# A change to a kernel

A Trainium2 kernel in raw Bass for eight cores. Each change is traced through the code before it is run; then its result is given, and at the end why.

## The inputs

From the reference program:

~~~python
kernel_name = 'mk_seq_preln_d1_jaxref_1024_f5beac'
def setup_inputs(seed: int = 0):
    np.random.seed(seed)
    _w = jnp.asarray
    def _L0_attn_setup():
        import jax, jax.numpy as jnp
        import numpy as np
        HEADS = 16
        key = jax.random.key(seed)
        k0, k1, k2, k3 = jax.random.split(key, 4)
        B, S, E, D = (4, 2048, 1024, 64)
        return {'x': jax.random.normal(k0, (B, S, E), dtype=jnp.float32), 'Wq': jax.random.normal(k1, (E, D), dtype=jnp.float32) * E ** (-0.5), 'Wk': jax.random.normal(k2, (E, D), dtype=jnp.float32) * E ** (-0.5), 'Wv': jax.random.normal(k3, (E, D), dtype=jnp.float32) * E ** (-0.5)}
    _L0_attn_in = _L0_attn_setup()
    def _L0_ffn_setup():
        import jax, jax.numpy as jnp
        import numpy as np
        DIM = 1024
        def _reference_tuple_inner(x, W_r, W_k, W_v, mu_r, mu_k):
            B, T, C = x.shape
            x_prev = jnp.concatenate([jnp.zeros((B, 1, C), x.dtype), x[:, :-1, :]], axis=1)
            xr = mu_r * x + (1.0 - mu_r) * x_prev
            xk = mu_k * x + (1.0 - mu_k) * x_prev
            r = jax.nn.sigmoid(jnp.einsum('btc,dc->btd', xr, W_r))
            k = jnp.einsum('btc,dc->btd', xk, W_k)
            k_act = jnp.square(jax.nn.relu(k))
            out = r * jnp.einsum('btc,dc->btd', k_act, W_v)
            new_state = x[:, -1, :]
            return (out, new_state)
        key = jax.random.key(seed)
        ks = jax.random.split(key, 6)
        B, T, C = (8, 2048, DIM)
        x = jax.random.normal(ks[0], (B, T, C), dtype=jnp.float32)
        s = 1.0 / np.sqrt(C)
        W_r = jax.random.uniform(ks[1], (C, C), jnp.float32, -s, s)
        W_k = jax.random.uniform(ks[2], (C, C), jnp.float32, -s, s)
        W_v = jax.random.uniform(ks[3], (C, C), jnp.float32, -s, s)
        mu_r = jax.random.uniform(ks[4], (C,), jnp.float32)
        mu_k = jax.random.uniform(ks[5], (C,), jnp.float32)
        return {'x': x, 'W_r': W_r, 'W_k': W_k, 'W_v': W_v, 'mu_r': mu_r, 'mu_k': mu_k}
    _L0_ffn_in = _L0_ffn_setup()
    _d = {
        "L0_attn_x": _L0_attn_in["x"],
        "L0_attn_Wq": _L0_attn_in["Wq"],
        "L0_attn_Wk": _L0_attn_in["Wk"],
        "L0_attn_Wv": _L0_attn_in["Wv"],
        "L0_ffn_W_r": _L0_ffn_in["W_r"],
        "L0_ffn_W_k": _L0_ffn_in["W_k"],
        "L0_ffn_W_v": _L0_ffn_in["W_v"],
        "L0_ffn_mu_r": _L0_ffn_in["mu_r"],
        "L0_ffn_mu_k": _L0_ffn_in["mu_k"],
    }
    _x0 = _d["L0_attn_x"]
    _d["L0_attn_x"] = jax.random.normal(jax.random.fold_in(jax.random.key(seed), 1), (4, 4096, 1024), dtype=_x0.dtype)
    del _x0
    return _d
~~~

## The kernel

This version passes the check below. Parts that the changes do not touch are left out, as marked.

~~~python
import numpy as np
from contextlib import ExitStack
import concourse.bass as bass
import concourse.mybir as mybir
from concourse.bass_utils import run_bass_kernel_spmd
F32 = mybir.dt.float32
BF16 = mybir.dt.bfloat16
AF = mybir.ActivationFunctionType
ALU = mybir.AluOpType
AX = mybir.AxisListType
S = 4096
C = 1024
D = 64
CT = 8
KT = 32
TT = 32
TOWN = 16
EPS = 1e-5
RC = 1.0 / C
NPT = 16
NA = 12
NF2 = 20
NB = 64
FBLK = [1, 2, 3, 0]
LN2SEQ = [3] + list(range(4, 16)) + [0, 1, 2]
LN2OUT = list(range(16))
_PROGRAM_CACHE = {}
# ... lines 28 to 55 left out
def build_program():
    nc = bass.Bass("TRN2", target_bir_lowering=False)
    x_in = nc.dram_tensor("x_in", [S, C], F32, kind="ExternalInput").ap()
    wqk_in = nc.dram_tensor("wqk_in", [128, 8 * 128], F32, kind="ExternalInput").ap()
    wv_in = nc.dram_tensor("wv_in", [128, 8 * D], F32, kind="ExternalInput").ap()
    wr_in = nc.dram_tensor("wr_in", [128, 8 * C], F32, kind="ExternalInput").ap()
    wk_in = nc.dram_tensor("wk_in", [128, 8 * C], F32, kind="ExternalInput").ap()
    wv2_in = nc.dram_tensor("wv2_in", [128, 8 * C], F32, kind="ExternalInput").ap()
    mu_in = nc.dram_tensor("mu_in", [128, 16], F32, kind="ExternalInput").ap()
    xh_in = nc.dram_tensor("xh_in", [128, 8], F32, kind="ExternalInput").ap()
    hmask_in = nc.dram_tensor("hmask_in", [128, 1], F32, kind="ExternalInput").ap()
    idsw_in = nc.dram_tensor("idsw_in", [128, 256], F32, kind="ExternalInput").ap()
    y_out = nc.dram_tensor("y_out", [2048, C], F32, kind="ExternalOutput").ap()
    groups = unit_order()
    units = [u for g in groups for u in g]
    NU = len(units)
# ... lines 72 to 107 left out
    with ctx:
        idsw = e(nc.sbuf_tensor("idsw", [128, 256], BF16))
        mu = e(nc.sbuf_tensor("mu", [128, 16], F32))
        hmask = e(nc.sbuf_tensor("hmask", [128, 1], F32))
        xh = e(nc.sbuf_tensor("xh", [128, 8], F32))
        onesf = e(nc.sbuf_tensor("onesf", [128, 128], F32))
        mhalf = e(nc.sbuf_tensor("mhalf", [128, 2], F32))
        dumb = e(nc.sbuf_tensor("dumb", [128, 4], F32))
        bnst = e(nc.sbuf_tensor("bnst", [128, 4, 12], F32))
        ag = e(nc.sbuf_tensor("ag", [128, TT, 2], F32))
        nmean = e(nc.sbuf_tensor("nmean", [128, TT], F32))
        vpe = e(nc.sbuf_tensor("vpe", [128, TT], F32))
        rstd = e(nc.sbuf_tensor("rstd", [128, TT], F32))
        so = e(nc.sbuf_tensor("so", [128, TOWN], F32))
        sp = e(nc.sbuf_tensor("sp", [128, TOWN], F32))
        nmean2 = e(nc.sbuf_tensor("nmean2", [128, TOWN], F32))
        vpe2 = e(nc.sbuf_tensor("vpe2", [128, TOWN], F32))
        rstd2 = e(nc.sbuf_tensor("rstd2", [128, TOWN], F32))
        nmr2 = e(nc.sbuf_tensor("nmr2", [128, TOWN], F32))
        negm = e(nc.sbuf_tensor("negm", [128, KT], F32))
        ellp = e(nc.sbuf_tensor("ellp", [128, KT * 8], F32))
        ell = e(nc.sbuf_tensor("ell", [128, KT], F32))
        rell = e(nc.sbuf_tensor("rell", [128, KT], F32))
        hx = e(nc.sbuf_tensor("hx", [128, 16], F32))
        hs = e(nc.sbuf_tensor("hs", [128, 8], F32))
        hz = e(nc.sbuf_tensor("hz", [128, 8], F32))
        junkL = e(nc.sbuf_tensor("junkL", [128, 3, 1024 + KT], BF16))
        vs = e(nc.sbuf_tensor("vs", [128, KT * D], BF16))
        def opens(cms):
            return [cm.__enter__() for cm in cms]
        def closes(cms):
            for cm in reversed(cms):
                cm.__exit__(None, None, None)
        wqk_cm = [nc.sbuf_tensor("wqk", [128, 8, 128], BF16),
                  nc.sbuf_tensor("wv", [128, 8, D], BF16)]
        wqk, wv = opens(wqk_cm)
        closes(wqk_cm)
        xf_cm = [nc.sbuf_tensor("xf", [128, TOWN, D], F32)]
        xf, = [e(cm) for cm in xf_cm]
        p0_cm = [nc.sbuf_tensor("P0", [128, 16, 2048], BF16)]
        P0, = opens(p0_cm)
        closes(p0_cm)
        x1_cm = [nc.sbuf_tensor("x1", [128, TOWN, C], F32)]
        x1, = [e(cm) for cm in x1_cm]
        r1a_cm = [nc.sbuf_tensor("xst", [128, 8, C], F32),
                  nc.sbuf_tensor("zst", [128, 8, C], BF16),
                  nc.sbuf_tensor("zT", [128, 2, 8, 1024], BF16)]
        xst, zst, zT = opens(r1a_cm)
        closes(r1a_cm)
        r1b_cm = [nc.sbuf_tensor("wr", [128, 8, C], BF16),
                  nc.sbuf_tensor("wk", [128, 8, C], BF16),
                  nc.sbuf_tensor("wv2", [128, 8, C], BF16),
                  nc.sbuf_tensor("z1T", [128, 8, 1040], BF16)]
        wr, wk, wv2, z1T = [e(cm) for cm in r1b_cm]
        fold_cm = [nc.sbuf_tensor("fold", [128, 896], F32)]
        fold, = opens(fold_cm)
        closes(fold_cm)
        r1c_cm = [nc.sbuf_tensor("xr", [128, 8, 512], BF16),
                  nc.sbuf_tensor("z1", [128, 2, C], BF16),
                  nc.sbuf_tensor("z1k", [128, C], BF16),
                  nc.sbuf_tensor("fill1", [128, 448], F32)]
        xr, z1, z1k, _f1 = [e(cm) for cm in r1c_cm]
        r2a_cm = [nc.sbuf_tensor("qk1", [128, S], BF16),
                  nc.sbuf_tensor("qk2", [128, S], BF16),
                  nc.sbuf_tensor("Prot", [128, 4, 2048], BF16),
                  nc.sbuf_tensor("junk", [128, 3, 1024], BF16),
                  nc.sbuf_tensor("vT", [128, 2, 512], BF16),
                  nc.sbuf_tensor("v_sb", [128, 4, 2, 4, D], BF16)]
        qk1, qk2, Prot, junk, vT, v_sb = opens(r2a_cm)
        closes(r2a_cm)
        r2b_cm = [nc.sbuf_tensor("dxk", [128, 2, 8, 512], BF16),
                  nc.sbuf_tensor("rr", [128, 4, C], BF16),
                  nc.sbuf_tensor("ka", [128, 8, 512], BF16),
                  nc.sbuf_tensor("tmp", [128, C], F32),
                  nc.sbuf_tensor("out_tok", [128, TOWN, D], F32),
                  nc.sbuf_tensor("rl", [128, 2, 1024], BF16)]
        dxk, rr, ka, tmp, out_tok, rl = [e(cm) for cm in r2b_cm]
        w8 = tmp[:, 0:512].rearrange("p (a d) -> p a d", d=D)
        od8 = tmp[:, 512:1024].rearrange("p (a d) -> p a d", d=D)
        F = [e(nc.psum_tensor(f"F{i}", [128, 1024], F32)) for i in range(2)]
        tx_cm = [nc.psum_tensor(f"tx{i}", [128, 8, 128], BF16) for i in range(2)]
        tx = opens(tx_cm)
        closes(tx_cm)
        F.append(e(nc.psum_tensor("F2", [128, 1024], F32)))
        tb_cm = [nc.psum_tensor(f"tb{i}", [128, 8, 128], BF16) for i in range(2)]
        tb = opens(tb_cm)
        closes(tb_cm)
        tf_cm = [nc.psum_tensor(f"tf{i}", [128, 512], F32) for i in range(2)]
        tf = opens(tf_cm)
        closes(tf_cm)
        acc = e(nc.psum_tensor("acc", [128, TOWN, D], F32))
        sem = lambda name: e(nc.semaphore(name))
        D_ID = sem("D_ID")
        D_WQK = sem("D_WQK")
        D_WV = sem("D_WV")
        D_C = sem("D_C")
        D_X = [sem(f"D_X{s}") for s in range(8)]
        D_ZT = [sem(f"D_ZT{s}") for s in range(8)]
        D_R = [sem(f"D_R{t}") for t in range(TOWN)]
        D_WR = sem("D_WR")
        D_WK = sem("D_WK")
        D_WV2 = sem("D_WV2")
        D_T2 = [sem(f"D_T2{i}") for i in range(2)]
        D_Y = sem("D_Y")
        V_C = sem("V_C")
        V_ST = sem("V_ST")
        G_ST = sem("G_ST")
        G_Z = sem("G_Z")
        P_T = sem("P_T")
        A_T = sem("A_T")
        V_T = sem("V_T")
        P_QK = sem("P_QK")
        V_QK = sem("V_QK")
        P_SW = sem("P_SW")
        V_SW = sem("V_SW")
        P_V = sem("P_V")
        V_V = sem("V_V")
        P_VT = sem("P_VT")
        V_VT = sem("V_VT")
        P_MX = sem("P_MX")
        V_MX = sem("V_MX")
        P_S = sem("P_S")
        A_EXP = sem("A_EXP")
        V_VS = sem("V_VS")
        P_O = sem("P_O")
        A_TOK = sem("A_TOK")
        G_XF = sem("G_XF")
# ... lines 235 to 237 left out
        V_NM = sem("V_NM")
        A_SD = sem("A_SD")
# ... lines 240 to 244 left out
        V_D = sem("V_D")
        V_XR = sem("V_XR")
        V_XK = sem("V_XK")
        P_R = sem("P_R")
        A_SIG = sem("A_SIG")
        P_K = sem("P_K")
        A_RL = sem("A_RL")
        A_KA = sem("A_KA")
        P_F = sem("P_F")
        V_TMP = sem("V_TMP")
        V_Y = sem("V_Y")
        P_H = sem("P_H")
        V_H = sem("V_H")
        G_H = sem("G_H")
        block = e(nc.Block())
        def own_p(kt):
            return P0[:, kt, :] if kt < 16 else Prot[:, kt % 4, :]
        zt_n = lambda i: 16 * ((i - NPT) // 8 + 1)
        def vkt(kt):
            return v_sb[:, kt // 8, (kt // 4) % 2, kt % 4, :]
        c_blk = lambda q: 16 + 512 * (FBLK[q] % 2)
        xr_n = lambda q, j: 8 + j if q == 0 else 2 * q + 10 + j // 2
        xk_n = lambda q: 8 + q
        LN2GRP = [(3, 8), (8, 16), (0, 3)]
        ln2_grp = lambda t_: 0 if 3 <= t_ < 8 else 1 if t_ >= 8 else 2
        x1_n = lambda q, j: 2 + 4 * q + j
        NP2 = 3
        X1SEQ = [1, 0, 2, 3, 4]
        vx1_n = lambda s: (X1SEQ.index(s) if s < 5 else s) + 1
        FSEQ = []
        for q in range(4):
            FSEQ += [(kind, q, i) for kind in "RKV" for i in range(4)]
        f_at = {p: i for i, p in enumerate(FSEQ)}
        f_unit = lambda *p: F[f_at[p] % 3]
        t2_n = lambda s: 16 * ((s - NP2) // 2 + 1)
        @block.sync
        def _(sy):
            def load_x(i):
                if i >= 8:
                    sy.wait_ge(G_Z, i - 7)
                sy.dma_start(out=xst[:, i % 8, :],
                             in_=x_in[i * 128:(i + 1) * 128, :]).then_inc(D_X[i % 8], 16)
            def turn_z(i):
                sc = i // 8
                sy.wait_ge(G_Z, i + 1)
                if i % 8 == 0:
                    sy.wait_ge(P_QK, 2 * (sc - 2) + 2)
                    sy.wait_ge(P_V, 2 * (sc - 2) + 2)
                sy.dma_start_transpose(
                    out=zT[:, sc % 2, :, (i % 8) * 128:(i % 8 + 1) * 128],
                    in_=zst[:, i % 8, :]).then_inc(D_ZT[i % 8], 16)
# ... lines 296 to 303 left out
            for i in range(26, TT):
                load_x(i)
            sy.dma_start(out=mu[:, :], in_=mu_in).then_inc(D_C, 16)
            sy.dma_start(out=hmask[:, :], in_=hmask_in).then_inc(D_C, 16)
            sy.dma_start(out=xh[:, :], in_=xh_in).then_inc(D_C, 16)
            for i in range(24, TT):
                turn_z(i)
            for t_ in range(TOWN):
                sy.wait_ge(P_O, out_pos[t_] + 1)
                sy.dma_start(out=x1[:, t_, :],
                             in_=x_in[t_ * 128:(t_ + 1) * 128, :]).then_inc(D_R[t_], 16)
            for s in range(NP2, 5):
                c0 = 16 + 128 * (LN2SEQ[s] % 8)
                sy.wait_ge(A_Z1, s + 1)
                sy.dma_start_transpose(out=z1T[:, :, c0:c0 + 128],
                                       in_=z1[:, s % 2, :]).then_inc(D_T2[s % 2], 16)
            for q in range(4):
                if q < 3:
                    for j in range(4):
                        s = x1_n(q + 1, j) - 1
                        t_ = LN2SEQ[s] if s < 16 else 3
                        c0 = 16 + 128 * (t_ % 8)
                        if s < 16:
                            sy.wait_ge(A_Z1, s + 1)
                        else:
                            sy.wait_ge(D_T2[s % 2], t2_n(s - 2))
                        if q >= 1:
                            sy.wait_ge(V_XK, xk_n(q - 1))
                        sy.dma_start_transpose(
                            out=z1T[:, :, c0:c0 + 128],
                            in_=z1[:, s % 2, :] if s < 16 else z1k[:, :]
                            ).then_inc(D_T2[s % 2], 16)
                for j in range(4):
                    t_ = 4 * FBLK[q] + j
                    for h in range(2 if 4 * q + j == 15 else 1):
                        cs = slice(512 * h, 512 * h + 512) if 4 * q + j == 15 else slice(0, C)
                        sy.wait_ge(V_Y, 4 * q + j + 1 + h)
                        sy.dma_start(out=y_out[t_ * 128:(t_ + 1) * 128, cs],
                                     in_=x1[:, t_, cs]).then_inc(D_Y, 16)
            sy.wait_ge(D_Y, 16 * (TOWN + 1))
        @block.gpsimd
        def _(g):
            g.dma_start(out=idsw[:, :], in_=idsw_in).then_inc(D_ID, 16)
            g.wait_ge(D_X[1], 16)
            g.dma_start(out=wqk[:, :, :].rearrange("p a b -> p (a b)"),
                        in_=wqk_in).then_inc(D_WQK, 16)
            g.wait_ge(V_C, 2)
            def scale(a, w, n):
                g.wait_ge(V_ST, 3 * (a + w))
                g.tensor_scalar(nmean[:, a:a + w], ag[:, a:a + w, 0], -1.0, None,
                                ALU.mult).then_inc(G_ST, 1)
                g.tensor_scalar(vpe[:, a:a + w], ag[:, a:a + w, 1], EPS, None,
                                ALU.add).then_inc(G_ST, 1)
                g.wait_ge(G_ST, 3 * n + 2)
                g.tensor_tensor(rstd[:, a:a + w], vpe[:, a:a + w],
                                bass.AP(mhalf, 0, [[2, 128], [0, w]]),
                                ALU.pow).then_inc(G_ST, 1)
                g.wait_ge(G_ST, 3 * n + 3)
            def apply(i):
                if NPT <= i - 8:
                    g.wait_ge(D_ZT[i % 8], zt_n(i - 8))
                elif i >= 8:
                    g.wait_ge(P_T, i - 7)
                g.tensor_scalar(zst[:, i % 8, :], xst[:, i % 8, :],
                                nmean[:, i:i + 1], rstd[:, i:i + 1],
                                ALU.add, ALU.mult).then_inc(G_Z, 1)
# ... lines 370 to 379 left out
            g.dma_start(out=wr[:, :, :].rearrange("p a b -> p (a b)"),
                        in_=wr_in).then_inc(D_WR, 16)
            for t_ in range(TOWN):
                g.wait_ge(D_R[t_], 16)
                n = 4 * t_
# ... lines 385 to 398 left out
                if t_ == 8:
                    g.dma_start(out=wv2[:, :, :].rearrange("p a b -> p (a b)"),
                                in_=wv2_in).then_inc(D_WV2, 16)
            for i in (1, 2):
# ... lines 403 to 414 left out
        def _(v):
# ... lines 416 to 418 left out
            def stats_a(i):
                v.wait_ge(D_X[i % 8], 16 * (i // 8 + 1))
                v.bn_stats(bnst[:, i % 4, 0:6], xst[:, i % 8, 0:512]).then_inc(V_ST, 1)
            def stats_b(i):
                v.bn_stats(bnst[:, i % 4, 6:12], xst[:, i % 8, 512:1024]).then_inc(V_ST, 1)
                v.wait_ge(V_ST, 3 * i + 2)
                v.bn_aggr(ag[:, i, :], bnst[:, i % 4, :]).then_inc(V_ST, 1)
            def stats(i):
                stats_a(i)
                stats_b(i)
            def t_evac(i):
                v.wait_ge(P_T, i + 1)
                v.tensor_copy(zT[:, i // 8, :, (i % 8) * 128:(i % 8 + 1) * 128],
                              tx[i % 2][:, :, :]).then_inc(V_T, 1)
            def qk_evac(n):
                v.wait_ge(P_QK, n + 1)
                v.tensor_copy(qk1[:, n * 512:(n + 1) * 512], tf[0][:, :]).then_inc(V_QK, 1)
            def sw_evac(n):
                v.wait_ge(P_SW, n + 1)
                v.tensor_copy(qk2[:, n * 512:(n + 1) * 512], tf[1][:, :]).then_inc(V_SW, 1)
            def v_evac(sc):
                v.wait_ge(P_V, 2 * sc + 2)
                v.tensor_copy(vT[:, sc % 2, :], tf[1][:, :]).then_inc(V_V, 1)
            def vt_evac(sc):
                v.wait_ge(P_VT, sc + 1)
                v.tensor_copy(v_sb[:, sc, :, :, :],
                              tb[1][:, 0:4, :].rearrange("p m (h d) -> p h m d", d=D)
                              ).then_inc(V_VT, 1)
            def mx(n):
                v.wait_ge(P_MX, n + 1)
                v.reduce_max(negm[:, 4 * n:4 * n + 4],
                             tf[0][:, :].rearrange("p (a b) -> p a b", b=128),
                             axis=AX.X, negate=True).then_inc(V_MX, 1)
            for i in range(9):
                stats(i)
# ... lines 454 to 517 left out
            for kt in range(KT):
# ... lines 519 to 524 left out
                v.tensor_scalar(vs[:, kt * D:(kt + 1) * D], vkt(kt),
                                rell[:, kt:kt + 1], None, ALU.mult).then_inc(V_VS, 1)
            def ln2_x1(s):
                t_ = LN2SEQ[s]
                v.wait_ge(D_R[t_], 16)
                v.wait_ge(G_XF, 4 * t_ + 4)
                v.tensor_tensor(
                    x1[:, t_, :], x1[:, t_, :],
                    bass.AP(out_tok, t_ * D, [[TOWN * D, 128], [0, 16], [1, D]]),
                    ALU.add).then_inc(V_X1, 1)
            def ln2_stats(i):
# ... lines 536 to 545 left out
                v.wait_ge(V_ST2, n + 1)
                v.scalar_tensor_tensor(od, bass.AP(so, a, [[TOWN, 128], [1, b - a], [0, D]]),
                                       -1.0 / D, o, ALU.mult, ALU.add).then_inc(V_ST2, 1)
                v.wait_ge(V_ST2, n + 3)
# ... lines 550 to 557 left out
            def ln2_shift(i):
                a, b = LN2GRP[i]
                if i == 0:
                    v.wait_ge(A_SD, 1)
                    v.reciprocal(rstd2[:, a:b], vpe2[:, a:b]).then_inc(R_ST2, 1)
                v.wait_ge(V_ST2, 7 * i + 7)
                v.wait_ge(R_ST2, i + 1)
                v.tensor_tensor(nmr2[:, a:b], nmean2[:, a:b], rstd2[:, a:b],
                                ALU.mult).then_inc(V_NM, 1)
            def mix_d(c0, w, o, q, n_d):
                v.tensor_tensor(dxk[:, q % 2, :, o:o + w], z1T[:, :, c0:c0 + w],
                                z1T[:, :, c0 - 1:c0 + w - 1], ALU.subtract).then_inc(V_D, 1)
                v.wait_ge(V_D, n_d)
            def mix_r(c0, w, o, q):
                for ct in range(CT):
                    ins = v.scalar_tensor_tensor(
                        xr[:, ct, o:o + w], dxk[:, q % 2, ct, o:o + w], mu[:, ct:ct + 1],
                        z1T[:, ct, c0 - 1:c0 + w - 1], ALU.mult, ALU.add)
                    if ct == CT - 1 or q == 0 and o == 0:
                        ins.then_inc(V_XR, 1)
            def mix_k(q):
                c0 = c_blk(q)
                v.wait_ge(V_XR, xr_n(q, 3))
                for ct in range(CT):
                    ins = v.scalar_tensor_tensor(
                        dxk[:, q % 2, ct, :], dxk[:, q % 2, ct, :], mu[:, 8 + ct:9 + ct],
                        z1T[:, ct, c0 - 1:c0 + 511], ALU.mult, ALU.add)
                    if ct == CT - 1 or q == 0:
                        ins.then_inc(V_XK, 1)
            def mix_half(q, h):
                c0 = c_blk(q) + 256 * h
                for s in (x1_n(q, 2 * h) - 1, x1_n(q, 2 * h + 1) - 1):
                    v.wait_ge(D_T2[s % 2], t2_n(s))
                mix_d(c0, 256, 256 * h, q, 3 + 2 * q + h)
                v.wait_ge(P_R, 4 * (q - 1) + 2 * h + 2)
                mix_r(c0, 256, 256 * h, q)
            def result(q, j):
                t_ = 4 * FBLK[q] + j
                v.wait_ge(P_F, 4 * q + j + 1)
                v.wait_ge(A_SIG, 4 * q + j + 1)
                if q or j:
                    v.wait_ge(V_Y, 4 * q + j)
                if 4 * q + j < 15:
                    v.tensor_tensor(tmp[:, :], f_unit("V", q, j)[:, :], rr[:, j, :],
                                    ALU.mult).then_inc(V_TMP, 1)
                    v.wait_ge(V_TMP, 4 * q + j + 1)
                    v.tensor_tensor(x1[:, t_, :], x1[:, t_, :], tmp[:, :],
                                    ALU.add).then_inc(V_Y, 1)
                else:
                    for h in range(2):
                        cs = slice(512 * h, 512 * h + 512)
                        v.wait_ge(P_F, 16 + h)
                        v.tensor_tensor(tmp[:, cs], f_unit("V", q, j)[:, cs], rr[:, j, cs],
                                        ALU.mult).then_inc(V_TMP, 1)
                        v.wait_ge(V_TMP, 16 + h)
                        v.tensor_tensor(x1[:, t_, cs], x1[:, t_, cs], tmp[:, cs],
                                        ALU.add).then_inc(V_Y, 1)
            v.wait_ge(A_TOK, 1)
            v.wait_ge(G_XF, 4 * TOWN)
            ln2_stats(0)
            ln2_x1(X1SEQ[0])
            ln2_shift(0)
            ln2_x1(X1SEQ[1])
            v.wait_ge(P_H, 2)
            v.tensor_copy(hs[:, 7:8], F[0][:, 0:1]).then_inc(V_H, 1)
            ln2_x1(X1SEQ[2])
            ln2_x1(X1SEQ[3])
            v.wait_ge(P_T2, 2)
            v.tensor_copy(z1T[:, :, c_blk(0) - 1:c_blk(0)],
                          tx[0][:, :, 127:128]).then_inc(V_T2, 1)
            v.wait_ge(D_C, 48)
            v.wait_ge(A_T2, 1)
            v.wait_ge(V_T2, 1)
            mix_d(c_blk(0), 128, 0, 0, 1)
            mix_r(c_blk(0), 128, 0, 0)
            v.wait_ge(A_T2, 2)
            mix_d(c_blk(0) + 128, 128, 128, 0, 2)
            mix_r(c_blk(0) + 128, 128, 128, 0)
            ln2_x1(X1SEQ[4])
            v.wait_ge(D_T2[1], t2_n(3))
            mix_d(c_blk(0) + 256, 128, 256, 0, 3)
            mix_r(c_blk(0) + 256, 128, 256, 0)
            v.wait_ge(D_T2[0], t2_n(4))
            mix_d(c_blk(0) + 384, 128, 384, 0, 4)
            mix_r(c_blk(0) + 384, 128, 384, 0)
            for q in range(4):
                mix_k(q)
                if q == 1:
                    v.wait_ge(P_H, 3)
                    v.wait_ge(V_H, 3)
                    v.reduce_sum(hs[:, 0:2],
                                 tf[1][:, 0:16].rearrange("p (a b) -> p a b", b=8),
                                 axis=AX.X).then_inc(V_H, 1)
                    v.wait_ge(V_H, 4)
# ... lines 652 to 659 left out
                if q == 0:
# ... lines 661 to 667 left out
                    ln2_stats(1)
                    ln2_x1(5)
                    ln2_x1(6)
                    ln2_shift(1)
                    ln2_x1(7)
                    ln2_x1(8)
                    ln2_stats(2)
                    ln2_shift(2)
                if q == 1:
                    for s in range(9, 13):
                        ln2_x1(s)
                if q == 2:
                    for s in range(13, 16):
                        ln2_x1(s)
                    v.wait_ge(G_H, 1)
                    v.tensor_scalar(hz[:, :], hx[:, 0:8], hs[:, 5:6], hs[:, 4:5],
                                    ALU.subtract, ALU.mult).then_inc(V_H, 1)
                    v.wait_ge(V_H, 8)
                    v.tensor_scalar(z1T[:, :, 15], hz[:, :], hmask[:, 0:1], None,
                                    ALU.mult).then_inc(V_H, 1)
                    v.wait_ge(V_H, 9)
                if q < 3:
                    if q == 0:
                        v.wait_ge(G_C0, 1)
                    if q >= 1:
                        v.wait_ge(P_K, 4 * q)
                    mix_half(q + 1, 0)
                    if q == 0:
                        result(q, 0)
                        result(q, 1)
                    mix_half(q + 1, 1)
                for j in range(0 if q else 2, 4):
                    result(q, j)
        @block.tensor
        def _(t):
            ident = idsw[:, 0:128]
            swap = idsw[:, 128:256]
            def T(i):
                t.wait_ge(G_Z, i + 1)
                if i - 2 >= NA:
                    t.wait_ge(V_T, i - 1 - NA)
                elif i >= 2:
                    t.wait_ge(A_T, i - 1)
                for ct in range(CT):
                    ins = t.transpose(tx[i % 2][:, ct, :],
                                      zst[:, i % 8, ct * 128:(ct + 1) * 128], ident)
                ins.then_inc(P_T, 1)
            def QK(n, a=0, b=CT):
                if n == 0:
                    t.wait_ge(D_WQK, 16)
                if n < 3:
                    t.wait_ge(A_T, 4 * n + 4)
                elif n < 4:
                    t.wait_ge(V_T, 4 * n + 4 - NA)
                else:
                    for i in range(4 * n, 4 * n + 4):
                        t.wait_ge(D_ZT[i % 8], zt_n(i))
                if n >= 1:
                    t.wait_ge(V_MX, n)
                for ct in range(a, b):
                    ins = t.matmul(tf[0][:, :], wqk[:, ct, :],
                                   zT[:, (n // 2) % 2, ct, (n % 2) * 512:(n % 2 + 1) * 512],
                                   start=(ct == 0), stop=(ct == CT - 1),
                                   skip_group_check=True)
                if b == CT:
                    ins.then_inc(P_QK, 1)
            def SW(n):
                t.wait_ge(V_QK, n + 1)
                if n in (1, 2, 5, 7):
                    t.wait_ge(V_SW, n)
                elif n:
                    t.wait_ge(V_VT, 1 if n == 3 else n // 2)
                t.matmul(tf[1][:, :], swap, qk1[:, n * 512:(n + 1) * 512],
                         start=True, stop=True, skip_group_check=True).then_inc(P_SW, 1)
            def MX(n):
                h = slice(64, 128) if n else slice(0, 64)
                kk, qq = (qk1, qk2) if n else (qk2, qk1)
                t.wait_ge(V_QK, n + 1)
                if n == 0:
                    t.wait_ge(V_SW, 1)
                for a in range(4):
                    kt = 4 * n + a
                    ins = t.matmul(tf[0][:, a * 128:(a + 1) * 128],
                                   kk[h, kt * 128:(kt + 1) * 128], qq[h, 0:512:4],
                                   start=True, stop=True, skip_group_check=True,
                                   tile_position=(64 if n else 0, 0))
                ins.then_inc(P_MX, 1)
            def VP(sc, a=0, b=CT):
                if sc == 0:
                    t.wait_ge(D_WV, 16)
                t.wait_ge(V_SW, 2 * sc + 2 if sc else 3)
                for ct in range(a, b):
                    for h in range(2):
                        ins = t.matmul(tf[1][64 * h:64 * h + 64, :], wv[:, ct, :],
                                       zT[:, sc % 2, ct, h * 512:(h + 1) * 512],
                                       start=(ct == 0), stop=(ct == CT - 1),
                                       skip_group_check=True, tile_position=(0, 64 * h))
                        if ct == CT - 1:
                            ins.then_inc(P_V, 1)
            def VT(sc):
                t.wait_ge(V_V, sc + 1)
                for m in range(4):
                    ins = t.transpose(tb[1][:, m, :],
                                      vT[:, sc % 2, m * 128:(m + 1) * 128], ident)
                ins.then_inc(P_VT, 1)
            def fill(u_):
                kt, i0, w = units[u_]
# ... lines 775 to 781 left out
                t.matmul(f[:, 0:512], qk2[0:64, kt * 128:(kt + 1) * 128],
                         qk1[0:64, i0:i0 + 512], start=True, stop=True,
                         skip_group_check=True, tile_position=(0, 0)).then_inc(P_S, 1)
                if w == 1024:
                    t.matmul(f[:, 512:1024], qk1[64:128, kt * 128:(kt + 1) * 128],
                             qk2[64:128, i0 + 512:i0 + 1024], start=True, stop=True,
                             skip_group_check=True, tile_position=(64, 0)).then_inc(P_S, 1)
            def out_mm(kt):
                t.wait_ge(V_VS, 3 * kt + 3)
                for i, t_ in enumerate(LN2OUT):
                    ins = t.matmul(acc[:, t_, :], own_p(kt)[:, t_ * 128:(t_ + 1) * 128],
                                   vs[:, kt * D:(kt + 1) * D],
                                   start=(kt == out_seq[0] and i % 8 == 0), stop=(kt == KT - 1),
                                   skip_group_check=True)
                    if i == 15 or kt == KT - 1 and i == 7:
                        ins.then_inc(P_O, 1)
            begun = 0
            def scores(n):
                nonlocal begun
                for _ in range(n):
                    fill(begun)
                    begun += 1
            def QK2(n):
                QK(n, 0, 4)
                scores(1)
                QK(n, 4, CT)
            def VP2(sc):
                VP(sc, 0, 4)
                scores(1)
                VP(sc, 4, CT)
            t.wait_ge(D_ID, 16)
            T(0)
# ... lines 814 to 895 left out
            for kt in range(KT):
                for h in range(2):
                    ins = t.matmul(F[0][64 * h:64 * h + 64, 0:1],
                                   vs[:, kt * D:(kt + 1) * D],
                                   junkL[:, halo_unit[kt] % 3, 1054 - kt:1055 - kt],
                                   start=(kt == 0), stop=(kt == KT - 1),
                                   skip_group_check=True,
                                   tile_position=(0, 64 * h))
                    if kt == KT - 1:
                        ins.then_inc(P_H, 1)
            def T2(s, n, to):
                t.wait_ge(A_Z1, n)
                for ct in range(CT):
                    src = (z1k[:, ct * 128:(ct + 1) * 128] if s == 0
                           else z1[:, s % 2, ct * 128:(ct + 1) * 128])
                    ins = t.transpose(to[:, ct, :], src, ident)
                ins.then_inc(P_T2, 1)
            def f_free(*p):
                if f_at[p] >= 3:
                    kind, q, i = FSEQ[f_at[p] - 3]
                    if kind == "R":
                        t.wait_ge(A_SIG, 4 * q + i + 1)
                    elif kind == "K":
                        t.wait_ge(A_RL, 4 * q + i + 1)
                    else:
                        t.wait_ge(V_TMP, 4 * q + i + 1)
            def R(q, j):
                if q == 0 and j == 0:
                    t.wait_ge(D_WR, 16)
                    t.wait_ge(V_H, 1)
                else:
                    t.wait_ge(V_XR, xr_n(q, j))
                f_free("R", q, j)
                f = f_unit("R", q, j)
                for ct in range(CT):
                    if q == 0 and j == 0:
                        t.wait_ge(V_XR, ct + 1)
                    for hh in range(2):
                        ins = t.matmul(f[:, hh * 512:(hh + 1) * 512],
                                       xr[:, ct, j * 128:(j + 1) * 128],
                                       wr[:, ct, hh * 512:(hh + 1) * 512],
                                       start=(ct == 0), stop=(ct == CT - 1),
                                       skip_group_check=True)
                ins.then_inc(P_R, 1)
            def K(q, k_):
                if q == 0 and k_ == 0:
                    t.wait_ge(D_WK, 16)
                else:
                    t.wait_ge(V_XK, xk_n(q) if q else 8)
                f_free("K", q, k_)
                f = f_unit("K", q, k_)
                for dd in range(2):
                    dt = 2 * k_ + dd
                    for ct in range(CT):
                        if q == 0 and k_ == 0 and dd == 0:
                            t.wait_ge(V_XK, ct + 1)
                        ins = t.matmul(f[:, dd * 512:(dd + 1) * 512],
                                       wk[:, ct, dt * 128:(dt + 1) * 128],
                                       dxk[:, q % 2, ct, :],
                                       start=(ct == 0), stop=(ct == CT - 1),
                                       skip_group_check=True)
                ins.then_inc(P_K, 1)
            def V(q, j):
                if q == 0 and j == 0:
                    t.wait_ge(D_WV2, 16)
                f_free("V", q, j)
                f = f_unit("V", q, j)
                last = 4 * q + j == 15
                for i in range(16):
                    dt, hh = (i % 8, i // 8) if last else (i // 2, i % 2)
                    if j == 0 and i % 4 == 0:
                        t.wait_ge(A_KA, 4 * q + dt // 2 + 1)
                    ins = t.matmul(f[:, hh * 512:(hh + 1) * 512],
                                   ka[:, dt, j * 128:(j + 1) * 128],
                                   wv2[:, dt, hh * 512:(hh + 1) * 512],
                                   start=(dt == 0), stop=(dt == CT - 1),
                                   skip_group_check=True)
                    if i == 15 or last and i == 7:
                        ins.then_inc(P_F, 1)
            def warm(n):
                for i in range(n):
                    t.matmul(F[1][:, 0:512], ident, qk2[:, 0:512], start=True, stop=True,
                             skip_group_check=True)
            warm(11)
            T2(1, 1, tx[1])
            warm(1)
            T2(0, 2, tx[0])
            warm(2)
            t.wait_ge(A_TOK, 3)
            T2(2, 3, tb[0])
            warm(1)
            for q in range(4):
                for j in range(4):
                    R(q, j)
# ... lines 990 to 993 left out
                if q == 0:
                    t.wait_ge(V_C, 2)
                    t.wait_ge(V_H, 3)
                    t.matmul(tf[1][:, 0:16], onesf[:, :], hx[:, :], start=True, stop=True,
                             skip_group_check=True).then_inc(P_H, 1)
        @block.scalar
        def _(sc):
            sc.wait_ge(V_C, 3)
            sc.activation(dumb[:, 1:2], dumb[:, 0:1], AF.Exp)
            def t_evac(i):
                sc.wait_ge(P_T, i + 1)
                sc.activation(zT[:, i // 8, :, (i % 8) * 128:(i % 8 + 1) * 128],
                              tx[i % 2][:, :, :], AF.Copy).then_inc(A_T, 1)
            def exps(u_):
                kt, i0, w = units[u_]
                if u_ in g_first:
                    sc.wait_ge(V_MX, g_first[u_] + 1)
                if i0 == 0 and kt >= 20:
                    sc.wait_ge(P_O, out_pos[kt - 4] + 1)
                if i0 < 2048:
                    dst = own_p(kt)[:, i0:i0 + w]
                elif i0 == 2048:
                    dst = junk[:, u_ % 3, :]
                else:
                    dst = junkL[:, u_ % 3, 31 - kt:31 - kt + 1024]
                sc.wait_ge(P_S, ps_after[u_])
# ... lines 1020 to 1035 left out
            sc.activation(out_tok[:, 0:3, :], acc[:, 0:3, :], AF.Copy).then_inc(A_TOK, 1)
            def ln2_apply(s):
                t_ = LN2SEQ[s]
                sc.wait_ge(V_X1, vx1_n(s))
                sc.wait_ge(V_NM, ln2_grp(t_) + 1)
                if s == 3:
                    sc.wait_ge(P_T2, 1)
                elif s == 4:
                    sc.wait_ge(P_T2, 3)
                elif s > 4:
                    sc.wait_ge(D_T2[s % 2], t2_n(s - 2))
                sc.activation(z1k[:, :] if s == 0 else z1[:, s % 2, :], x1[:, t_, :],
                              AF.Identity,
                              bias=nmr2[:, t_:t_ + 1],
                              scale=rstd2[:, t_:t_ + 1]).then_inc(A_Z1, 1)
            def sig(q, j):
                sc.wait_ge(P_R, 4 * q + j + 1)
                if q >= 1:
                    sc.wait_ge(V_TMP, 4 * (q - 1) + j + 1)
                sc.activation(rr[:, j, :], f_unit("R", q, j)[:, :], AF.Sigmoid).then_inc(A_SIG, 1)
            def relu_sq(q, k_):
                sc.wait_ge(P_K, 4 * q + k_ + 1)
                sc.activation(rl[:, k_ % 2, :], f_unit("K", q, k_)[:, :], AF.Relu).then_inc(A_RL, 1)
                if q >= 1 and k_ == 0:
                    sc.wait_ge(P_F, 4 * q)
                sc.wait_ge(A_RL, 4 * q + k_ + 1)
                sc.activation(ka[:, 2 * k_:2 * k_ + 2, :].rearrange("p a b -> p (a b)"),
                              rl[:, k_ % 2, :], AF.Square).then_inc(A_KA, 1)
            sc.wait_ge(V_ST2, 6)
            sc.activation(vpe2[:, 3:8], vpe2[:, 3:8], AF.Sqrt).then_inc(A_SD, 1)
            ln2_apply(1)
            ln2_apply(0)
            sc.wait_ge(P_T2, 1)
            sc.activation(z1T[:, :, c_blk(0):c_blk(0) + 128], tx[1][:, :, :],
                          AF.Copy).then_inc(A_T2, 1)
            ln2_apply(2)
            ln2_apply(3)
            sc.wait_ge(P_T2, 3)
            sc.activation(z1T[:, :, c_blk(0) + 128:c_blk(0) + 256], tb[0][:, :, :],
                          AF.Copy).then_inc(A_T2, 1)
            sc.activation(dumb[:, 3:4], dumb[:, 0:1], AF.Sigmoid)
            for q in range(4):
                for j in range(4):
                    sig(q, j)
                    if q == 0 and j == 0:
                        ln2_apply(4)
                nx = [x1_n(q + 1, j) - 1 for j in range(4)] if q < 3 else []
                if q == 0:
                    relu_sq(q, 0)
                    relu_sq(q, 1)
                    ln2_apply(nx[0])
                    relu_sq(q, 2)
                    ln2_apply(nx[1])
                    relu_sq(q, 3)
                    ln2_apply(nx[2])
                    ln2_apply(nx[3])
                    continue
                if nx:
                    ln2_apply(nx[0])
                relu_sq(q, 0)
                if nx:
                    ln2_apply(nx[1])
                relu_sq(q, 1)
                if nx:
                    ln2_apply(nx[2])
                relu_sq(q, 2)
                if nx and nx[3] < 16:
                    ln2_apply(nx[3])
                relu_sq(q, 3)
    return nc
def kernel(L0_attn_x, L0_attn_Wq, L0_attn_Wk, L0_attn_Wv,
           L0_ffn_W_r, L0_ffn_W_k, L0_ffn_W_v, L0_ffn_mu_r, L0_ffn_mu_k):
# ... lines 1108 to 1116 left out
    def rows(w):
        n = w.shape[1]
        return np.ascontiguousarray(w.reshape(8, 128, n).transpose(1, 0, 2).reshape(128, 8 * n))
    wqk = rows(np.concatenate([Wq, Wk], axis=1))
    wv = rows(Wv)
    wr, wk, wv2 = rows(Wr.T), rows(Wkf.T), rows(Wvf.T)
    mu_sb = np.ascontiguousarray(
        np.concatenate([mur.reshape(8, 128).T, muk.reshape(8, 128).T], axis=1))
# ... lines 1125 to 1130 left out
    for c in range(8):
# ... lines 1132 to 1135 left out
        in_maps.append({
            "x_in": xp,
            "wqk_in": wqk, "wv_in": wv,
            "wr_in": wr, "wk_in": wk, "wv2_in": wv2,
            "mu_in": mu_sb,
            "xh_in": np.ascontiguousarray(xp[S - 1].reshape(8, 128).T),
# ... lines 1142 to 1146 left out
    for c in range(8):
        b, h = c // 2, c % 2
        y[b, h * 2048:(h + 1) * 2048] = np.asarray(res.results[c]["y_out"])
    return y
~~~

## The check

Each version is built for the chip and then run in the instruction-level simulator with its race detector on. The run must end, and the outputs must be finite and agree with the reference within bounds. A version can fail by a data race, a semaphore race, a deadlock, NaN or inf, wrong values, a read of memory that it has not written, or a refusal by the build. The simulator fills memory that was never written with NaN and refuses most reads of bytes that still belong to an earlier tile.

## Change 1, to the kernel above

~~~diff
--- before.py
+++ after.py
@@ -271,6 +271,7 @@
         NP2 = 3
         X1SEQ = [1, 0, 2, 3, 4]
         vx1_n = lambda s: (X1SEQ.index(s) if s < 5 else s) + 1
+        LASTCS = [slice(0, 512), slice(512, 768), slice(768, 1024)]
         FSEQ = []
         for q in range(4):
             FSEQ += [(kind, q, i) for kind in "RKV" for i in range(4)]
@@ -335,12 +336,11 @@
                             ).then_inc(D_T2[s % 2], 16)
                 for j in range(4):
                     t_ = 4 * FBLK[q] + j
-                    for h in range(2 if 4 * q + j == 15 else 1):
-                        cs = slice(512 * h, 512 * h + 512) if 4 * q + j == 15 else slice(0, C)
+                    for h, cs in enumerate(LASTCS if 4 * q + j == 15 else [slice(0, C)]):
                         sy.wait_ge(V_Y, 4 * q + j + 1 + h)
                         sy.dma_start(out=y_out[t_ * 128:(t_ + 1) * 128, cs],
                                      in_=x1[:, t_, cs]).then_inc(D_Y, 16)
-            sy.wait_ge(D_Y, 16 * (TOWN + 1))
+            sy.wait_ge(D_Y, 16 * (TOWN + 2))
         @block.gpsimd
         def _(g):
             g.dma_start(out=idsw[:, :], in_=idsw_in).then_inc(D_ID, 16)
@@ -604,8 +604,7 @@
                     v.tensor_tensor(x1[:, t_, :], x1[:, t_, :], tmp[:, :],
                                     ALU.add).then_inc(V_Y, 1)
                 else:
-                    for h in range(2):
-                        cs = slice(512 * h, 512 * h + 512)
+                    for h, cs in enumerate(LASTCS):
                         v.wait_ge(P_F, 16 + h)
                         v.tensor_tensor(tmp[:, cs], f_unit("V", q, j)[:, cs], rr[:, j, cs],
                                         ALU.mult).then_inc(V_TMP, 1)
@@ -622,6 +621,7 @@
             v.tensor_copy(hs[:, 7:8], F[0][:, 0:1]).then_inc(V_H, 1)
             ln2_x1(X1SEQ[2])
             ln2_x1(X1SEQ[3])
+            ln2_x1(X1SEQ[4])
             v.wait_ge(P_T2, 2)
             v.tensor_copy(z1T[:, :, c_blk(0) - 1:c_blk(0)],
                           tx[0][:, :, 127:128]).then_inc(V_T2, 1)
@@ -633,7 +633,6 @@
             v.wait_ge(A_T2, 2)
             mix_d(c_blk(0) + 128, 128, 128, 0, 2)
             mix_r(c_blk(0) + 128, 128, 128, 0)
-            ln2_x1(X1SEQ[4])
             v.wait_ge(D_T2[1], t2_n(3))
             mix_d(c_blk(0) + 256, 128, 256, 0, 3)
             mix_r(c_blk(0) + 256, 128, 256, 0)
@@ -695,8 +694,9 @@
                     if q == 0:
                         result(q, 0)
                         result(q, 1)
+                        result(q, 2)
                     mix_half(q + 1, 1)
-                for j in range(0 if q else 2, 4):
+                for j in range(0 if q else 3, 4):
                     result(q, j)
         @block.tensor
         def _(t):
@@ -960,9 +960,17 @@
                     t.wait_ge(D_WV2, 16)
                 f_free("V", q, j)
                 f = f_unit("V", q, j)
-                last = 4 * q + j == 15
+                if 4 * q + j == 15:
+                    for cs in LASTCS:
+                        for dt in range(CT):
+                            ins = t.matmul(f[:, cs], ka[:, dt, j * 128:(j + 1) * 128],
+                                           wv2[:, dt, cs],
+                                           start=(dt == 0 and cs.start % 512 == 0),
+                                           stop=(dt == CT - 1), skip_group_check=True)
+                        ins.then_inc(P_F, 1)
+                    return
                 for i in range(16):
-                    dt, hh = (i % 8, i // 8) if last else (i // 2, i % 2)
+                    dt, hh = i // 2, i % 2
                     if j == 0 and i % 4 == 0:
                         t.wait_ge(A_KA, 4 * q + dt // 2 + 1)
                     ins = t.matmul(f[:, hh * 512:(hh + 1) * 512],
@@ -970,8 +978,7 @@
                                    wv2[:, dt, hh * 512:(hh + 1) * 512],
                                    start=(dt == 0), stop=(dt == CT - 1),
                                    skip_group_check=True)
-                    if i == 15 or last and i == 7:
-                        ins.then_inc(P_F, 1)
+                ins.then_inc(P_F, 1)
             def warm(n):
                 for i in range(n):
                     t.matmul(F[1][:, 0:512], ident, qk2[:, 0:512], start=True, stop=True,
@@ -1073,19 +1080,18 @@
             sc.wait_ge(P_T2, 3)
             sc.activation(z1T[:, :, c_blk(0) + 128:c_blk(0) + 256], tb[0][:, :, :],
                           AF.Copy).then_inc(A_T2, 1)
+            ln2_apply(4)
             sc.activation(dumb[:, 3:4], dumb[:, 0:1], AF.Sigmoid)
             for q in range(4):
                 for j in range(4):
                     sig(q, j)
-                    if q == 0 and j == 0:
-                        ln2_apply(4)
                 nx = [x1_n(q + 1, j) - 1 for j in range(4)] if q < 3 else []
                 if q == 0:
                     relu_sq(q, 0)
                     relu_sq(q, 1)
                     ln2_apply(nx[0])
+                    ln2_apply(nx[1])
                     relu_sq(q, 2)
-                    ln2_apply(nx[1])
                     relu_sq(q, 3)
                     ln2_apply(nx[2])
                     ln2_apply(nx[3])
~~~

### Trace

1. The diff, hunk by hunk.
   - `LASTCS` is a new list of three column slices: 0:512, 512:768, 768:1024.
   - Sync: the last output row block is stored in three pieces. The final wait becomes `16 * (TOWN + 2)` on `D_Y`.
   - Vector, `result`: the last unit is handled in three pieces, touching `tmp`, `x1`, F, `P_F`, `V_TMP` and `V_Y`.
   - Vector: `ln2_x1(X1SEQ[4])` moves ahead of the `P_T2` wait, touching `x1[:, 7, :]` and `V_X1`.
   - Vector: `result(0, 2)` moves between the two `mix_half` calls of q = 0.
   - Tensor, `V`: the last unit becomes three accumulation groups with three `P_F` increments. Other units keep one.
   - Scalar: `ln2_apply(4)` moves before the dummy sigmoid, and `ln2_apply(nx[1])` before `relu_sq(0, 2)`. These touch `z1` and `A_Z1`.

2. Store counts. Blocks 0 to 14 give 15 DMAs and the last gives 3, so 18 × 16 = 288, and `16 * (16 + 2)` = 288. The sync waits on `V_Y` for the last block are 16, 17 and 18. Vector gives 15 `V_Y` increments before it and three in it, in slice order, so each store follows the add of its own columns.

3. Counts in the last `result`. `P_F` stands at 15 after unit 14, and the new branch increments after each slice: 16, 17, 18. `v.wait_ge(P_F, 16 + h)` asks for 16, 17, 18. `V_TMP` is 15 before, and the waits `16 + h` match three increments. `A_SIG` 16 precedes the first piece. The counts agree; bank ownership is taken up in step 9.

4. `ln2_x1(X1SEQ[4])`, s = 4, t_ = `LN2SEQ[4]` = 7. Could the count in `vx1_n` break? The calls remain in the order 1, 0, 2, 3, 4, so s = 4 still makes `V_X1` 5. It waits `D_R[7]`, and `v.wait_ge(G_XF, 4 * TOWN)` has already passed, so it needs nothing from the P_T2 or A_T2 steps that now follow it. `out_tok` and `x1[:, 7, :]` are therefore as ready as before.

5. `ln2_apply(4)` on scalar. It waits `V_X1` 5, `V_NM` 1 (`ln2_grp(7)` = 0) and `P_T2` 3. It writes `z1[:, 0, :]`, last written for s = 2 and read by `T2(2, 3, tb[0])`, the third `P_T2` increment, so the overwrite is ordered. Can it block? Vector reaches `V_X1` 5 after `P_H` 2 and before its waits on `P_T2` and `A_T2`, and scalar has already issued both `A_T2` activations. No cycle. Call order is 1, 0, 2, 3, 4, so `A_Z1` 5 still means s = 4 for the sync wait `s + 1`.

6. `ln2_apply(nx[1])`: nx for q = 0 is 5, 6, 7, 8. s = 6 waits `V_X1` 7, `V_NM` 2 and `D_T2[0]` at `t2_n(4)` = 16. The preceding s = 5 already waits `V_NM` 2, and Vector issues `ln2_x1(6)` before `ln2_shift(1)`. The s = 4 transpose frees slot 0 and needs only `A_Z1` 5. Order among the applies is unchanged. The body of `ln2_stats` is partly left out, but s = 5 already depended on it at this place. This move closes with no new dependence.

7. `result(0, 2)` before `mix_half(1, 1)`. It needs `P_F` 3, `A_SIG` 3 and `V_Y` 2. `V(0, 2)` has index 10 in FSEQ, so `f_free` looks at index 7, K(0, 3), and waits `A_RL` 4. `relu_sq(0, 3)` needs P_K 4 and the s = 6 apply, neither of which needs mix_half(1, 1). Next, R(1, 0) waits `V_XR` `xr_n(1, 0)` = 12: q = 0 gives 8 + 3 = 11 and half 0 makes 12. R(1, 2) asks 13, given by half 1, after result(0, 2). R(1, 1) needs `V_TMP` 3, now given sooner. Remaining results run over `range(3, 4)` for q = 0, so every j is done once and `V_Y` stays in order. No deadlock here; the loop at lines 990 to 993 is left out, but it holds the K and V calls in FSEQ order as the F rotation demands.

8. The new groups in `V(3, 3)`. Its FSEQ index is 47, so the unit is F[47 % 3] = F[2]. F[2] follows two 4 KiB tensors (`tx` was closed first), so it covers bytes 8192 to 12287 of each partition: banks 4 and 5. Slice 0:512 is bank 4; 512:768 and 768:1024 are the two halves of bank 5. Is the third group, with `start` false at dt 0, summed onto stale data? The second group's start clears the written-bits of the entire 2 KiB bank, as the Trainium skill's PSUM page states, and its matmuls set only columns 512 to 767. Columns 768 to 1023 have clear bits, so dt 0 overwrites and dt 1 to 7 add. The values come out right. `f_free` waits `V_TMP` 13 for V(3, 0). `A_KA` is waited only at j = 0, as before, and PE has passed it by j = 3.

9. Does a reader touch bank 5 while PE writes it? PE issues group 512:768, increments `P_F` to 17, then goes straight on to eight matmuls at 768:1024; the branch holds no wait between slices. Vector, at h = 1, passes `v.wait_ge(P_F, 16 + h)` = 17 and runs `v.tensor_tensor(tmp[:, cs], f_unit("V", q, j)[:, cs], ...)` reading F[2][:, 512:768]. Nothing orders that read against the third group. The columns are disjoint, yet the bank and all four quadrants are the same. The PSUM page says a TensorE write and a VectorE read of one bank and quadrant at once raise a collision, disjoint columns included, and colliding reads mostly return wrong data.

10. Does another wait keep them apart? Vector first does h = 0: a 512-column multiply from PSUM (by the skill's `120 + FD` cycles, about 660 ns) and an add (about 600 ns), so h = 1 starts some 1.3 µs after `P_F` 16. PE spends about 8 × 109 ns = 0.87 µs on the second group and the same on the third, so the third runs from roughly 0.87 to 1.74 µs. The 512:768 read falls inside that window. In the earlier version the halves were 0:512 and 512:1024, one bank each, so the reader of half 0 never shared a bank with PE's half 1. The 512:768 / 768:1024 split removes that separation. This is an unordered access pair in one bank.

11. Remaining pieces. For h = 2, `P_F` 18 follows all PE work on F[2], so that read is safe. The h = 0 read is in bank 4 while PE is in bank 5, also safe. The stores read x1 slices already added.

12. Forecast. The counts, moved applies and moved results close, and the accumulation bits are right. The one fault is the Vector read of F[2][:, 512:768] after `P_F` 17 against PE's third group in the same bank with no wait between. The expected failure is a data race by PSUM bank conflict at the last unit. The residual doubt is whether the detector judges by bank rather than by bytes.

Verdict before the run: it fails with a data race (chance of passing: 24 in 100).

### Result

The version failed with a data race.

~~~text
PsumBankConflict: PSUM bank conflict (core 0): DVE READ(F2) and the earlier PE WRITE(F2) both use PSUM bank 5, partitions 0-31, and nothing orders them: the earlier instruction is PE instruction #1960 and engine DVE is only synchronized with PE instructions through #1952.
Prior Instruction I-3746 :  PE Matmult out=[dt.float32@F2_set+768:[[1024, 128], [1, 256]]] in=[dt.bfloat16@wv2_set+7936:[[8192, 128], [1, 256]], dt.bfloat16@ka_set+3968:[[4096, 128], [1, 128]]] start_tensor_calc=False stop_tensor_calc=True tile_size=(128, 128) tile_position=(0, 0)  update:S[P_F]++1
Current Instruction I-1364 : DVE TensorTensor out=[dt.float32@tmp_set+512:[[1024, 128], [1, 256]]] in=[dt.float32@F2_set+512:[[1024, 128], [1, 256]], dt.bfloat16@rr_set+3584:[[4096, 128], [1, 256]]] op=AluOpType.mult  update:S[V_TMP]++1
~~~

## Trying a fix

Step 9 found this fault. PE #1960 (`F2_set+768`) is the eighth matmul of the third group; Vector's multiply (`F2_set+512`) is synchronized only through #1952, the `P_F` 17 instruction. Vector's second piece must wait for `P_F` 18, which keeps all three slices and stores.

~~~diff
--- before.py
+++ after.py
@@ -606,5 +606,5 @@
                 else:
                     for h, cs in enumerate(LASTCS):
-                        v.wait_ge(P_F, 16 + h)
+                        v.wait_ge(P_F, 18 if h else 16)
                         v.tensor_tensor(tmp[:, cs], f_unit("V", q, j)[:, cs], rr[:, j, cs],
                                         ALU.mult).then_inc(V_TMP, 1)
~~~

With `P_F` at 18, both groups of bank 5 are complete before Vector reads either half; the piece at `h` = 0 still waits for 16 and reads bank 4 alone. PE has no wait between the three slices, so 18 always arrives and no deadlock is added. The `V_TMP`, `V_Y` and `D_Y` counts stay. A second fault hidden by the first remains possible, but this one falls in the last unit, so little runs after it. Chance of passing: 95 in 100.

The patched version passed the check.

The run confirms the cure on the simulator, not on a chip: Vector's second multiply now starts after the last `P_F`, so the bank has one user at a time. Some order between that read and the third group is needed while both slices share a bank. It gives up the overlap of that multiply with TensorE's third group. Another cure is to put that group in a free bank, such as one of `F[0]` after `V_TMP` 14, with `start` set on its first matmul and Vector reading it there. No run tested the moved calls alone.

## Why change 1 failed

The deciding rule, from the Trainium skill's PSUM page, is that TensorE and VectorE must be kept apart by bank and quadrant, not by column. Before the change the split at column 512 gave each half its own bank, so one wait per half was enough. On a chip, overlap would raise a collision error and mostly return wrong read data; harm depends on the timing, not run.

The trace in hindsight. Step 9 decided it, and step 8's bank placement of F2 made it possible; both hold. Step 10's overlap window is a timing estimate, not run, and the verdict does not need it. Step 12's doubt is settled: the checker judges by bank. Step 7 rested on a guess about the left-out K and V calls, and step 6 on the partly left-out `ln2_stats`; the patched version, which keeps those moves, ran through.

To carry over. When a PSUM accumulation is split into smaller groups with a semaphore increment after each, check that a reader released by one increment does not share a bank and quadrant with the groups TensorE issues next, unless another wait orders the two.
